# A change to a kernel

A Trainium2 kernel in raw Bass. Each change is traced through the code before it is run; then its result is given, and at the end why.

## The inputs

From the reference program:

~~~python
kernel_name = 'mk_decoder_postln_d2_seqx_r8_2d2056'
~~~

The reference program's inputs, by name, type and shape:

~~~text
x: float32 [2, 512, 128]
ctx_768: float32 [2, 77, 96]
mask_BxS_bf1: bool [2, 512]
mask_BxS2_bf1: bool [2, 77]
L0_attn_w_attn: float32 [128, 384]
L0_attn_w_proj: float32 [128, 128]
L0_xattn_Wq: float32 [128, 128]
L0_xattn_Wk: float32 [96, 128]
L0_xattn_Wv: float32 [96, 128]
L0_xattn_W_film_in: float32 [128, 256]
L0_xattn_b_film_in: float32 [256]
L0_xattn_W_film_out: float32 [128, 256]
L0_xattn_b_film_out: float32 [256]
L0_xattn_g_norm_in: float32 [128]
L0_xattn_b_norm_in: float32 [128]
L0_xattn_g_norm_out: float32 [128]
L0_xattn_b_norm_out: float32 [128]
L0_xattn_g_ffn: float32 [128]
L0_xattn_b_ffn: float32 [128]
L0_xattn_W1: float32 [128, 512]
L0_xattn_b1: float32 [512]
L0_xattn_W2: float32 [512, 128]
L0_xattn_b2: float32 [128]
L0_xattn_log_dt: float32 [128]
L0_xattn_A_re: float32 [128, 64]
L0_xattn_A_im: float32 [128, 64]
L0_xattn_C_re: float32 [128, 64]
L0_xattn_C_im: float32 [128, 64]
L0_xattn_D_skip: float32 [128]
L0_xattn_mod_gate: float32 []
L0_ffn_sim_matrix: float32 [128, 16]
L0_ffn_gates: float32 [16]
L0_ffn_q_proj: float32 [16, 128, 64]
L0_ffn_k_proj: float32 [16, 128, 64]
L0_ffn_v_proj: float32 [16, 128, 64]
L0_ffn_o_proj: float32 [16, 64, 128]
L1_attn_Wq: float32 [64, 128]
L1_attn_Wk: float32 [64, 128]
L1_attn_Wv: float32 [64, 128]
L1_attn_Qc: float32 [8, 64, 64]
L1_attn_Vc: float32 [8, 64, 128]
L1_attn_Wa_w: float32 [512, 128]
L1_attn_Wa_b: float32 [512]
L1_attn_Wo: float32 [128, 1024]
L1_attn_gamma: float32 [128]
L1_attn_beta: float32 [128]
L1_xattn_Wq: float32 [128, 128]
L1_xattn_bq: float32 [128]
L1_xattn_Wk: float32 [96, 128]
L1_xattn_bk: float32 [128]
L1_xattn_Wv: float32 [96, 128]
L1_xattn_bv: float32 [128]
L1_xattn_Wo: float32 [128, 128]
L1_xattn_bo: float32 [128]
L1_ffn_Wg: float32 [128, 16]
L1_ffn_W1: float32 [16, 128, 256]
L1_ffn_b1: float32 [16, 256]
L1_ffn_W11: float32 [16, 128, 256]
L1_ffn_b11: float32 [16, 256]
L1_ffn_W2: float32 [16, 256, 128]
L1_ffn_b2: float32 [16, 128]
L1_ffn_Ws1: float32 [128, 512]
L1_ffn_bs1: float32 [512]
L1_ffn_Ws11: float32 [128, 512]
L1_ffn_bs11: float32 [512]
L1_ffn_Ws2: float32 [512, 128]
L1_ffn_bs2: float32 [128]
~~~

## The kernel

This version passes the check below. Parts that the changes do not touch are left out, as marked.

~~~python
from contextlib import ExitStack
import numpy as np
import concourse.bass as bass
from concourse import mybir
F32 = mybir.dt.float32
BF16 = mybir.dt.bfloat16
U8 = mybir.dt.uint8
U32 = mybir.dt.uint32
ALU = mybir.AluOpType
ACT = mybir.ActivationFunctionType
AX = mybir.AxisListType
P = 128
B, T, C = 2, 512, 128
NT = B * T // P
HT = NT // B
BANKS = 8
F32R = mybir.dt.float32r
VERY_LOW = -3.0e38
def spread(ap, axis, shape):
    return ap.unsqueeze(axis).broadcast_to(shape)
# ... lines 21 to 24 left out
        ins = pe.matmul(out, weights[w], data[d], start=(start and n == 0),
                        stop=(stop and n == 2), **kw)
    return ins
def load_exp_and_log(act):
    act.preload_act_table_set("natural_log_exp_and_others")
class Steps:
    def __init__(self, eng, sem, start):
        self.eng, self.sem, self.n = eng, sem, start
    def mark(self, ins):
        ins.then_inc(self.sem, 1)
        self.n += 1
    def wait(self):
        self.eng.wait_ge(self.sem, self.n)
    def __call__(self, ins):
        self.mark(ins)
        self.wait()
class Slot:
    def __init__(self, ps, filled, drained, use):
        self.ps, self.filled, self.drained, self.use = ps, filled, drained, use
    def claim(self, pe):
        if self.use > 1:
            pe.wait_ge(self.drained, self.use - 1)
    def ready(self, eng):
        eng.wait_ge(self.filled, self.use)
    def taken(self, eng):
        eng.wait_ge(self.drained, self.use)
class Ring:
    def __init__(self, core):
        self.core, self.uses = core, [0] * BANKS
    def plan(self, names, banks):
        out, at = {}, 0
        for name in names:
            k = banks[at % len(banks)]
            at += 1
            self.uses[k] += 1
            out[name] = Slot(self.core.bank[k], self.core.filled[k], self.core.drained[k], self.uses[k])
        return out
class Core:
    def __init__(self, nc, ctx, io):
# ... lines 64 to 66 left out
        self.filled = [self.sem(f"bank{k}_filled") for k in range(BANKS)]
        self.drained = [self.sem(f"bank{k}_drained") for k in range(BANKS)]
        self.ring = Ring(self)
# ... lines 70 to 76 left out
    def sem(self, name):
        return self.ctx.enter_context(self.nc.semaphore(name))
# ... lines 79 to 88 left out
    def issue_loads(self, sp):
        for group, dst, src in self.to_load:
            sp.dma_start(dst, src).then_inc(self.loaded[group][0], 16)
        self.to_load = []
    def wait_loaded(self, eng, *groups):
        for g in groups:
            sem, n = self.loaded[g]
            eng.wait_ge(sem, n)
class Norm:
    def __init__(self, core):
        self.core = core
# ... lines 100 to 102 left out
        self.mean_var = core.tile("norm_mean_var", [P, 2, HT, 2])
        self.var = core.tile("norm_var", [P, 2, HT])
        self.log = core.tile("norm_log", [P, 2, HT])
# ... lines 106 to 112 stand in the diff
        for i in range(HT):
            step.mark(dve.bn_stats(self.stats[:, k, i], src[:, i]))
        step.wait()
        for i in range(HT):
            step.mark(dve.bn_aggr(self.mean_var[:, k, i], self.stats[:, k, i]))
        step.wait()
        dve.tensor_scalar(var, self.mean_var[:, k, :, 1], eps, None, ALU.add).then_inc(self.variance_ready, 1)
        dve.wait_ge(self.root_ready, self.on_dve)
        step(dve.tensor_tensor(square, root, root, ALU.mult))
# ... lines 122 to 129 stand in the diff
        act.wait_ge(self.variance_ready, self.on_act)
        step(act.activation(self.log[:, k], self.var[:, k], ACT.Ln))
        act.activation(self.root[:, k], self.log[:, k], ACT.Exp, scale=-0.5).then_inc(self.root_ready, 1)
KEPT = ("ident", "rows", "cols", "head_of", "ctxT")
# ... lines 134 to 136 left out
    plan = [("lin", "ident", None, F32, None)]
# ... lines 138 to 168 left out
    plan = []
# ... lines 170 to 176 left out
def late(core, plan, group, name, shape=None, dt=F32, src=None):
    src = core.io[name] if src is None else src
# ... lines 179 to 181 left out
    io, plan = core.io, []
# ... lines 183 to 190 left out
    io, plan = core.io, []
# ... lines 192 to 206 left out
        core.loaded[group] = (core.sem(f"{group}_loaded"), n)
    core.to_load += plan
def linear_attention(core, x, out):
    nc = core.nc
    H, D = 16, C // 16
    E = D + 1
    with ExitStack() as ctx:
        def sb(name, shape, dt=F32):
            return core.tile("lin_" + name, shape, dt, ctx)
        def sem(name):
            return ctx.enter_context(nc.semaphore("lin_" + name))
# ... lines 218 to 220 left out
        xT = sb("xT", [P, NT, P])
        qT = sb("qT", [P, NT, P])
# ... lines 223 to 228 left out
        scores = sb("scores", [P, 2, H, P])
# ... lines 230 to 239 left out
        plan = []
# ... lines 241 to 248 left out
        ring = core.ring.plan(plan, range(BANKS - 1))
        running = core.bank[BANKS - 1][:, 0:H * E]
        ones_ready = sem("ones_ready")
# ... lines 252 to 449 left out
NMODE, HD2, G = 64, 32, 77
LA, LB = 32, 16
LT = T // P
ROUND = 12582912.0
SELECTED = -3.3e38
K_TOP = 32
class StateSpaceKernel:
    def __init__(self, core, ctx):
        def sb(name, shape, dt=F32):
            return core.tile("ssk_" + name, shape, dt, ctx)
        def sem(name):
            return ctx.enter_context(core.nc.semaphore("ssk_" + name))
        self.core, self.t = core, core.tiles
# ... lines 463 to 482 left out
    def half(self, n):
        return slice(n * P // 2, (n + 1) * P // 2)
# ... lines 485 to 491 left out
    def exps_and_sines(self, act):
# ... lines 493 to 506 left out
        for n, wave in enumerate(self.wave):
            act.wait_ge(self.near_fraction, n + 1)
            act.activation(wave[:, :, :], wave[:, :, :], ACT.Sin, scale=turn).then_inc(self.near_sines, 1)
    def far_sine(self, act, n):
        angle = self.angle[n][:, :, :]
        act.wait_ge(self.far_fraction_ready, n + 1)
        act.activation(angle, angle, ACT.Sin, scale=float(2 * np.pi)).then_inc(self.far_sines, 1)
    def fraction(self, dve, step, x, whole, offset=None):
# ... lines 515 to 550 left out
        th, sin, half, em, cm, re, im, nr, ni, q = (self.small[n][:, :] for n in (0, 2, 3, 4, 5, 6, 7, 8, 9, 1))
# ... lines 552 to 593 left out
    def multiply(self, pe, slot):
        slot.claim(pe)
        pe.wait_ge(self.near_done, 1)
        pe.wait_ge(self.far_done, 2)
        for d in range(P // 4):
            for j in range(4):
                ins = pe.matmul(slot.ps[32 * j:32 * j + LA, d * LB:(d + 1) * LB], self.far[:, 32 * j + d],
                                self.near[:, 32 * j + d], start=True, stop=True, skip_group_check=True)
        ins.then_inc(slot.filled, 1)
# ... lines 603 to 611 left out
def cross_attention_ssm(core, x, out):
    nc = core.nc
    t = core.tiles
    H = 4
    with ExitStack() as ctx:
        def sb(name, shape, dt=F32):
            return core.tile("xa_" + name, shape, dt, ctx)
        def sem(name):
            return ctx.enter_context(nc.semaphore("xa_" + name))
        ident = t["ident"]
        rows = {n: t["rows"][:, a:b] for n, (a, b) in core.rows.items()}
        bias = {n: t["cols"][:, a:b] for n, (a, b) in core.cols.items()}
        xT = sb("xT", [P, NT, P])
        qT = sb("qT", [P, NT, P])
        x_bias = qT
        k_wide = sb("k_wide", [P, B, H, G])
        v = sb("v", [G, B, P])
        mask_bias = sb("mask_bias", [P, B, G])
        text_weight = sb("text_weight", [P, NT])
        ones = sb("ones", [1, P])
        score = sb("score", [P, 2, H, G])
        left = sb("left", [P, 2, H, G])
        top = sb("top", [P, 2, 4, H, 8])
        prob = sb("prob", [P, 2, H, G])
        total = sb("total", [P, 2, H])
        mean = sb("mean", [P, NT, G])
        meanT = sb("meanT", [G, NT, P])
# ... lines 639 to 669 stand in the diff
        skip_ready = sem("skip_ready")
        part_ready, y_ready = sem("part_ready"), sem("y_ready")
        biased = sem("biased")
        xt_ready = sem("xt_ready")
        h_ready = sem("h_ready")
# ... lines 675 to 680 stand in the diff
                core.issue_loads(sp)
                core.kernel.turn_lags(sp, ring["taps"], lags)
            @block.tensor
            def _(pe):
# ... lines 685 to 689 left out
                s = ring["values"]
                s.claim(pe)
                for b in range(B):
# ... lines 693 to 699 stand in the diff
                        ins = pe.transpose(s.ps[:, i * P:(i + 1) * P], x[:, HT * b + i], ident[:, :])
                    ins.then_inc(s.filled, 1)
                    s.taken(pe)
                    s = ring[f"q{b}"]
# ... lines 704 to 719 stand in the diff
                    s = ring[name]
                    s.claim(pe)
                    for f in range(LT):
                        for l in range(LT):
                            ins = pe.matmul(s.ps[:, f * P:(f + 1) * P], w[:, l, f * P:(f + 1) * P], t["taps"][:, l],
# ... lines 725 to 739 stand in the diff
                    s.taken(pe)
# ... lines 741 to 748 stand in the diff
                    pe.wait_ge(u_ready, b + 1)
                    for name, w in ((f"xr{b}", t["cos_half"]), (f"xi{b}", t["sin_half"])):
                        s = ring[name]
                        s.claim(pe)
                        for f in range(LT):
                            for i in range(LT):
                                ins = pe.matmul(s.ps[:, f * P:(f + 1) * P], w[:, i, f * P:(f + 1) * P],
# ... lines 756 to 784 stand in the diff
                    s.claim(pe)
                    for j in range(4):
                        ring[f"up{b}{j}"].taken(pe)
                    for i in range(HT):
                        for j in range(4):
# ... lines 790 to 796 stand in the diff
            def _(act):
                step = core.steps(act, "act")
                load_exp_and_log(act)
                def move(name, dst, src=None):
                    s = ring[name]
                    s.ready(act)
                    act.copy(dst, s.ps[:, :] if src is None else src(s)).then_inc(s.drained, 1)
                core.norm.act(act, step)
                move("values", v[:, :, :], lambda s: s.ps[0:G, 0:B * P])
# ... lines 806 to 837 stand in the diff
                    s = ring[name]
                    s.ready(act)
# ... lines 840 to 858 stand in the diff
                for _ in range(2 * B - 1):
                    core.norm.act(act, step)
                core.keep("act", step)
# ... lines 862 to 867 stand in the diff
                    step(pool.tensor_scalar(left[:, k], left[:, k], SELECTED, None, ALU.is_equal))
                    pool.tensor_tensor(prob[:, k], left[:, k], prob[:, k], ALU.mult).then_inc(weighed, 1)
                def average(g):
                    k = g % 2
                    pool.wait_ge(total_ready, g + 1)
# ... lines 873 to 913 stand in the diff
                step = core.steps(dve, "dve")
                core.wait_loaded(dve, "xa")
                def norm_in(b):
                    core.norm.dve(dve, step, x[:, half(b)], u[:, half(b)])
                    step.wait()
                    step(dve.tensor_tensor(u[:, half(b)], u[:, half(b)], spread(rows["g_in"], 1, [P, HT, P]),
                                           ALU.mult))
                    dve.tensor_tensor(u[:, half(b)], u[:, half(b)], spread(rows["b_in"], 1, [P, HT, P]),
                                      ALU.add).then_inc(normed, 1)
                def select(g):
# ... lines 924 to 929 stand in the diff
                    for r in range(K_TOP // 8):
                        src = left if r else score
                        for hh in range(H):
                            if r:
                                dve.wait_ge(step.sem, step.n - (H - 1))
# ... lines 935 to 953 stand in the diff
                        ring["kernel_re"].taken(dve)
                        ring["kernel_im"].taken(dve)
# ... lines 956 to 967 stand in the diff
                    s.ready(dve)
                    dve.wait_ge(skip_ready, b + 1)
                    dve.tensor_tensor(xt[:, hb], s.ps[:, :].rearrange("p (i d) -> p i d", i=HT), xt[:, hb],
# ... lines 971 to 984 stand in the diff
                    s.ready(dve)
                    dve.wait_ge(biased, b + 1)
                    dve.tensor_tensor(xt[:, hb], s.ps[:, :].rearrange("p (i c) -> p i c", i=HT), u[:, hb],
                                      ALU.add).then_inc(s.drained, 1)
                    s.taken(dve)
                    core.norm.dve(dve, step, xt[:, hb], xt[:, hb])
                    step.wait()
                    step(dve.tensor_tensor(xt[:, hb], xt[:, hb], spread(rows["g_out"], 1, [P, HT, P]), ALU.mult))
# ... lines 993 to 999 stand in the diff
                    dve.tensor_tensor(k_wide[:, b], spread(s.ps[:, b * G:(b + 1) * G], 1, [P, H, G]),
# ... lines 1001 to 1023 stand in the diff
                step.wait()
                core.keep("dve", step)
NE, HD = 16, 64
def expert_attention(core, x, out):
    nc = core.nc
    t = core.tiles
    with ExitStack() as ctx:
        def sb(name, shape, dt=F32):
            return core.tile("ea_" + name, shape, dt, ctx)
        def sem(name):
            return ctx.enter_context(nc.semaphore("ea_" + name))
        ident = t["ident"]
        rows = {n: t["rows"][:, a:b] for n, (a, b) in core.rows.items()}
        xT = sb("xT", [P, NT, P])
        square = sb("square", [P, NT, P])
        sim_square = sb("sim_square", [P, NE])
        ones = sb("ones", [P, P])
# ... lines 1041 to 1047 left out
        gate = sb("gate", [P, NT, NE])
# ... lines 1049 to 1059 left out
        qT, kT = sb("qT", [HD, NT, P]), sb("kT", [HD, NT, P])
        v2 = sb("v2", [P, NT, 2, HD])
        top = sb("top", [P, NT])
        total = sb("total", [P, NT])
        prob = sb("prob", [P, 2, HT * P])
# ... lines 1065 to 1068 left out
        plan = ["size"]
# ... lines 1070 to 1080 left out
        ring = core.ring.plan(plan, range(4, BANKS))
# ... lines 1082 to 1087 left out
        shifted, exps = sem("shifted"), sem("exps")
# ... lines 1089 to 1093 left out
        def half(b):
            return slice(HT * b, HT * b + HT)
        with nc.Block() as block:
# ... lines 1097 to 1100 left out
            def _(pe):
# ... lines 1102 to 1105 left out
                pe.matmul(s.ps[:, 0:NE], ones[:, :], sim_square[:, :], start=True, stop=True).then_inc(s.filled, 1)
# ... lines 1107 to 1369 left out
NH, HC, HV = 8, 64, 128
NP = NH // 2
# ... lines 1372 to 1374 left out
BEFORE, WHOLE, AFTER, OWN, NSC = 0, NB, NB + 1, 2 * NB + 1, 3 * NB + 1
# ... lines 1376 to 1379 left out
        def sb(name, shape, dt=F32):
            return core.tile("ga_" + name, shape, dt, ctx)
        def sem(name):
            return ctx.enter_context(nc.semaphore("ga_" + name))
        ident = t["ident"]
        rows = {n: t["rows"][:, a:b] for n, (a, b) in core.rows.items()}
        xn = sb("xn", [P, NT, P])
        xT = sb("xT", [P, NT, P])
# ... lines 1388 to 1393 left out
        ones = sb("ones", [P, P])
# ... lines 1395 to 1404 left out
        scale_log, scale = two("scale_log", NP, NSC), sb("scale", [P, 3, NP, NSC])
        k_rows = two("k_rows", NP, P)
        scores = two("scores", 2, NP, P)
# ... lines 1408 to 1413 left out
        plan = ["vw"]
# ... lines 1415 to 1426 left out
        for stage, g in order():
            plan += [f"{n}_{g}" for n in stage_banks[stage] if not (n == "st" and g % HT == HT - 1)]
        ring = core.ring.plan(plan, range(BANKS))
        xn_ready = sem("xn_ready")
        ones_ready = sem("ones_ready")
# ... lines 1432 to 1445 left out
        def half(b):
            return slice(HT * b, HT * b + HT)
# ... lines 1448 to 1651 left out
                def back(g):
                    k = g % 2
                    s = ring[f"mix_{g}"]
                    s.ready(act)
                    if g >= 2:
                        ring[f"y_{g - 2}"].ready(act)
                    act.copy(mixed[:, k], s.ps[:, :].rearrange("p (h c) -> p h c", h=NP)).then_inc(s.drained, 1)
                    if g % HT < HT - 1:
                        act.wait_ge(state_ready, (NP - 1) * (carried(g) + 1))
                        ring[f"st_{g}"].taken(act)
                        if g == 0:
                            act.wait_ge(zeroed, 3)
                        for n in range(2):
                            act.copy(state_blocks[own(n), (g + 1) % 2, :, own(n)], state[own(n), (g + 1) % 2]
                                     ).then_inc(blocks_ready, 1)
# ... lines 1667 to 1804 left out
                def back(g):
                    if g % HT == HT - 1:
                        return
                    s = ring[f"st_{g}"]
                    s.ready(dve)
                    old, new = state[:, g % 2], state[:, (g + 1) % 2]
                    if g >= 2:
                        dve.wait_ge(blocks_ready, 2 * carried(g - 1))
                    if g % HT > 0:
                        dve.wait_ge(state_ready, (NP - 1) * carried(g))
                        ring[f"st_{g - 1}"].taken(dve)
                    for p in range(NP):
                        part = s.ps[:, p * HC:(p + 1) * HC]
                        if g % HT == 0:
                            ins = dve.tensor_copy(new[:, p], part)
                        else:
                            ins = dve.scalar_tensor_tensor(new[:, p], old[:, p], scale[:, g % 3, p, WHOLE:WHOLE + 1],
                                                           part, ALU.mult, ALU.add)
                        ins.then_inc(state_ready if p < NP - 1 else s.drained, 1)
# ... lines 1824 to 1865 left out
def cross_attention(core, x, out):
    nc = core.nc
    t = core.tiles
    H, D = 16, C // 16
    CLAMP = 10000.0
    AHEAD = 4
    STRIPS, SH = 4, 4
    SW = P // STRIPS
    with ExitStack() as ctx:
        def sb(name, shape, dt=F32):
            return core.tile("ca_" + name, shape, dt, ctx)
        def sem(name):
            return ctx.enter_context(nc.semaphore("ca_" + name))
        ident = t["ident"]
        rows = {n: t["rows"][:, a:b] for n, (a, b) in core.rows.items()}
        bias = {n: t["cols"][:, a:b] for n, (a, b) in core.cols.items()}
        xT = sb("xT", [P, NT, P])
        qT = sb("qT", [P, NT, P])
        keys = sb("keys", [P, B, G])
# ... lines 1885 to 1888 left out
        prob = sb("prob", [P, AHEAD, STRIPS, SH * G])
# ... lines 1890 to 1906 left out
        plan = ["keys", "values", "xT0", "q0", "xT1", "q1"]
        for stage, g in order():
            plan += [f"{n}_{g}" for n in stage_banks[stage]]
        ring = core.ring.plan(plan, range(STRIPS, BANKS))
        core.split_ready = core.sem("split_ready")
        core.high_ready = core.sem("high_ready")
        pads_zeroed, ones_ready = sem("pads_zeroed"), sem("ones_ready")
# ... lines 1914 to 1916 left out
        shifted, exps = sem("shifted"), sem("exps")
        x_bias_ready = sem("x_bias_ready")
        def half(b):
            return slice(HT * b, HT * b + HT)
# ... lines 1921 to 2008 left out
                def exp(g):
                    act.wait_ge(shifted, g + 1)
                    act.activation(prob[:, g % AHEAD], prob[:, g % AHEAD], ACT.Exp).then_inc(exps, 1)
# ... lines 2012 to 2039 left out
                def shift(g):
                    pool.wait_ge(most_ready, g + 1)
                    p = heads(prob[:, g % AHEAD])
                    pool.tensor_tensor(p, p, spread(most[:, g % AHEAD], 2, [P, H, G]), ALU.subtract).then_inc(shifted, 1)
# ... lines 2044 to 2127 left out
HE = 256
NU = NE + 2
# ... lines 2130 to 2137 left out
        def sb(name, shape, dt=F32):
            return core.tile("em_" + name, shape, dt, ctx)
        def sem(name):
            return ctx.enter_context(nc.semaphore("em_" + name))
        ident = t["ident"]
        rows = {n: t["rows"][:, a:b] for n, (a, b) in core.rows.items()}
        b_gate = t["cols"][:, core.cols["b1"][0]:core.cols["bs1"][1]]
        b_up = t["cols"][:, core.cols["b11"][0]:core.cols["bs11"][1]]
        xT = sb("xT", [P, NT, P])
# ... lines 2147 to 2149 left out
        gate = sb("gate", [P, NT, NU])
        total = sb("total", [P, NT])
# ... lines 2152 to 2160 left out
        plan = []
# ... lines 2162 to 2169 left out
        ring = core.ring.plan(plan, range(BANKS))
        shifted, exps = sem("shifted"), sem("exps")
        gate_ready = sem("gate_ready")
        x_bias_ready = sem("x_bias_ready")
        ones_ready = sem("ones_ready")
# ... lines 2175 to 2177 left out
        def half(b):
            return slice(HT * b, HT * b + HT)
# ... lines 2180 to 2388 left out
        core = Core(nc, ctx, io)
        core.norm = Norm(core)
        core.rows, core.cols = places(ROWS, ROW_SIZE, P), places(COLS, COL_SIZE, 1)
        x = [core.tile(f"x{n}", [P, NT, P]) for n in range(2)]
        core.experts = ctx.enter_context(ExitStack())
        core.early = ctx.enter_context(ExitStack())
# ... lines 2395 to 2432 left out
    top = (p < 64)[:, None]
# ... lines 2434 to 2467 left out
    up = [np.concatenate([f["L1_ffn_" + n], f["L1_ffn_" + m].reshape(P, 2, HE).transpose(1, 0, 2)], 0)
          for n, m in (("W1", "Ws1"), ("W11", "Ws11"))]
    a["em_up"] = np.concatenate(up, 2).transpose(1, 0, 2)
    down = np.concatenate([f["L1_ffn_W2"], f["L1_ffn_Ws2"].reshape(2, HE, P)], 0)
    a["em_down"] = down.reshape(NU, 2, P, P).transpose(2, 0, 1, 3)
    return a
def kernel(**inputs):
# ... lines 2475 to 2478 left out
    for name, a in lay_out(inputs).items():
        a = np.ascontiguousarray(a)
        arrays[f"in_{name}"] = a
        io[name] = nc.dram_tensor(f"in_{name}", a.shape, mybir.dt.from_np(a.dtype), kind="ExternalInput").ap()
# ... lines 2483 to 2486 left out
~~~

## The check

Each version is built for the chip and then run in the instruction-level simulator with its race detector on. The run must end, and the outputs must be finite and agree with the reference within bounds. A version can fail by a data race, a semaphore race, a deadlock, NaN or inf, wrong values, a read of memory that it has not written, or a refusal by the build. The simulator fills memory that was never written with NaN and refuses most reads of bytes that still belong to an earlier tile.

## Change 1, to the kernel above

~~~diff
--- before.py
+++ after.py
@@ -106,7 +106,7 @@
         self.root = core.tile("norm_root", [P, 2, HT])
         self.square = core.tile("norm_square", [P, 2, HT])
         self.on_dve = self.on_act = 0
-    def dve(self, dve, step, src, dst, eps=1e-5):
+    def dve(self, dve, step, src, dst, eps=1e-5, ready=None):
         k = self.on_dve % 2
         self.on_dve += 1
         var, root, square = self.var[:, k], self.root[:, k], self.square[:, k]
@@ -122,8 +122,12 @@
         step(dve.scalar_tensor_tensor(square, square, -0.5, var, ALU.mult, ALU.mult))
         step(dve.scalar_tensor_tensor(root, square, 1.5, root, ALU.add, ALU.mult))
         for i in range(HT):
-            step.mark(dve.tensor_scalar(dst[:, i], src[:, i], self.mean_var[:, k, i, 0:1], root[:, i:i + 1],
-                                        ALU.subtract, ALU.mult))
+            ins = dve.tensor_scalar(dst[:, i], src[:, i], self.mean_var[:, k, i, 0:1], root[:, i:i + 1],
+                                    ALU.subtract, ALU.mult)
+            if ready is None:
+                step.mark(ins)
+            else:
+                ins.then_inc(ready, 1)
     def act(self, act, step):
         k = self.on_act % 2
         self.on_act += 1
@@ -639,31 +643,36 @@
         cT = sb("cT", [P, NT, P])
         film = sb("film", [P, NT, 4, P])
         u = sb("u", [P, NT, P])
-        yr, yi = sb("yr", [P, LT, P]), sb("yi", [P, LT, P])
         part = [sb(f"part{n}", [P, LT, P]) for n in range(4)]
+        yr, yi = part[0], part[2]
         xt = sb("xt", [P, NT, P])
         lags = sb("lags", [P, LB, HD2])
         h = sb("h", [P, NT, P])
         hT = xT
         up = sb("up", [P, 4, NT, P])
-        plan = ["keys", "values"]
+        film_const = sb("film_const", [P, 2, 2, P])
+        norm_cols = sb("norm_cols", [P, 2])
+        w1 = sb("w1_scaled", [P, 4 * P])
+        b1 = sb("b1_moved", [P, 4])
+        plan = ["keys", "values", "consts"]
         for b in range(B):
-            plan += [f"xT{b}", f"q{b}"]
-        plan += [f"s{g}" for g in range(NT)] + ["taps", "kernel_re", "kernel_im"]
-        work = {b: {"film": [f"meanT{b}", f"c{b}"] + [f"film{g}" for g in range(HT * b, HT * b + HT)],
-                    "forth": [f"xr{b}", f"xi{b}"], "back": [f"y{b}"],
+            plan += [f"xT{b}", f"q{b}"] + [f"s{g}" for g in range(HT * b, HT * b + HT)]
+        plan += ["taps", "norm_cols", "b1", "kernel_re", "kernel_im"]
+        work = {b: {"mean": [f"meanT{b}"], "film": [f"c{b}"] + [f"film{g}" for g in range(HT * b, HT * b + HT)],
+                    "forth": [f"xr{b}", f"xi{b}"], "back": [f"y{b}"], "back_end": [],
                     "up": [f"hT{b}"] + [f"up{b}{j}" for j in range(4)], "down": [f"down{b}"]} for b in range(B)}
-        order = [("film", 0), ("forth", 0), ("back", 0), ("film", 1), ("forth", 1), ("up", 0), ("back", 1),
-                 ("down", 0), ("up", 1), ("down", 1)]
+        order = [("mean", 0), ("film", 0), ("forth", 0), ("mean", 1), ("back", 0), ("film", 1), ("back_end", 0),
+                 ("forth", 1), ("up", 0), ("back", 1), ("back_end", 1), ("down", 0), ("up", 1), ("down", 1)]
         for stage, b in order:
             plan += work[b][stage]
         ring = core.ring.plan(plan, range(BANKS))
-        consts_ready = sem("consts_ready")
-        shifted = sem("shifted")
+        consts_ready, ones_ready = sem("consts_ready"), sem("ones_ready")
+        selected, shifted = sem("selected"), sem("shifted")
         exps = sem("exps")
         mean_ready = sem("mean_ready")
         weighed, total_ready = sem("weighed"), sem("total_ready")
-        film_ready = sem("film_ready")
+        w1_ready = sem("w1_ready")
+        carried_ready = sem("carried_ready")
         normed = sem("normed")
         u_ready = sem("u_ready")
         x_bias_ready = sem("x_bias_ready")
@@ -675,6 +684,9 @@
         up_ready = sem("up_ready")
         def half(b):
             return slice(HT * b, HT * b + HT)
+        def filmed(eng, b):
+            for g in range(HT * b, HT * b + HT):
+                ring[f"film{g}"].taken(eng)
         with nc.Block() as block:
             @block.sync
             def _(sp):
@@ -693,7 +705,11 @@
                     ins = pe.matmul(s.ps[0:G, b * P:(b + 1) * P], t["ctxT"][:, b], t["xa_wv"][:, :], start=True,
                                     stop=True)
                 ins.then_inc(s.filled, 1)
-                for b in range(B):
+                pe.wait_ge(ones_ready, 1)
+                s = ring["consts"]
+                s.claim(pe)
+                pe.matmul(s.ps[:, :], ones[:, :], t["film_bias"][:, :], start=True, stop=True).then_inc(s.filled, 1)
+                def scores(b):
                     s = ring[f"xT{b}"]
                     s.claim(pe)
                     for i in range(HT):
@@ -704,16 +720,31 @@
                     s.claim(pe)
                     pe.matmul(s.ps[:, :], t["xa_wq"][:, :], xT[:, half(b)], start=True,
                               stop=True).then_inc(s.filled, 1)
-                ring["keys"].taken(pe)
-                pe.wait_ge(consts_ready, 2)
-                for g in range(NT):
-                    if g % HT == 0:
-                        ring[f"q{g // HT}"].taken(pe)
-                    s = ring[f"s{g}"]
-                    s.claim(pe)
-                    pe.matmul(s.ps[:, 0:H * G], qT[:, g], k_wide[:, g // HT], start=True,
-                              stop=True).then_inc(s.filled, 1)
+                    s.taken(pe)
+                    if b == 0:
+                        ring["keys"].taken(pe)
+                        pe.wait_ge(consts_ready, 1)
+                    for g in range(HT * b, HT * b + HT):
+                        s = ring[f"s{g}"]
+                        s.claim(pe)
+                        pe.matmul(s.ps[:, 0:H * G], qT[:, g], k_wide[:, g // HT], start=True,
+                                  stop=True).then_inc(s.filled, 1)
+                for b in range(B):
+                    scores(b)
                 core.kernel.multiply(pe, ring["taps"])
+                s = ring["norm_cols"]
+                s.claim(pe)
+                for n, name in enumerate(("g_ffn", "b_ffn")):
+                    ins = pe.matmul(s.ps[:, n:n + 1], rows[name][0:1, :], ones[:, 0:1], start=True, stop=True,
+                                    skip_group_check=True)
+                ins.then_inc(s.filled, 1)
+                s.taken(pe)
+                s = ring["b1"]
+                s.claim(pe)
+                for j in range(4):
+                    ins = pe.matmul(s.ps[:, j:j + 1], t["xa_w1"][:, j * P:(j + 1) * P], norm_cols[:, 1:2], start=True,
+                                    stop=True, skip_group_check=True)
+                ins.then_inc(s.filled, 1)
                 core.wait_loaded(pe, "kernel_dft")
                 pe.wait_ge(core.kernel.taps_in, 16)
                 for name, w in (("kernel_re", t["cos_lag"]), ("kernel_im", t["sin_lag"])):
@@ -725,15 +756,15 @@
                                             start=(l == 0), stop=(l == LT - 1), skip_group_check=True)
                     ins.then_inc(s.filled, 1)
                 ring["values"].taken(pe)
-                pe.wait_ge(consts_ready, 5)
-                def film_of(b):
+                def mean_of(b):
                     s = ring[f"meanT{b}"]
                     s.claim(pe)
                     for i in range(HT):
                         pe.wait_ge(mean_ready, HT * b + i + 1)
                         ins = pe.transpose(s.ps[0:G, i * P:(i + 1) * P], mean[:, HT * b + i], ident[:, :])
                     ins.then_inc(s.filled, 1)
-                    s.taken(pe)
+                def film_of(b):
+                    ring[f"meanT{b}"].taken(pe)
                     s = ring[f"c{b}"]
                     s.claim(pe)
                     pe.matmul(s.ps[:, :], v[:, b], meanT[:, half(b)], start=True, stop=True).then_inc(s.filled, 1)
@@ -741,8 +772,7 @@
                     for g in range(HT * b, HT * b + HT):
                         s = ring[f"film{g}"]
                         s.claim(pe)
-                        pe.matmul(s.ps[:, :], cT[:, g], t["xa_wfilm"][:, :], start=True, stop=False)
-                        pe.matmul(s.ps[:, :], ones[:, :], t["film_bias"][:, :], start=False,
+                        pe.matmul(s.ps[:, :], cT[:, g], t["xa_wfilm"][:, :], start=True,
                                   stop=True).then_inc(s.filled, 1)
                 def forth(b):
                     core.wait_loaded(pe, "dft")
@@ -756,29 +786,35 @@
                                                 u[:, HT * b + i], start=(i == 0), stop=(i == LT - 1),
                                                 skip_group_check=True)
                         ins.then_inc(s.filled, 1)
-                def back(b):
-                    pe.wait_ge(y_ready, 2 * b + 2)
+                def back(b, lags_of=range(LT // 2)):
                     s = ring[f"y{b}"]
-                    s.claim(pe)
-                    for l in range(LT):
+                    if lags_of.start == 0:
+                        pe.wait_ge(y_ready, 2 * b + 2)
+                        s.claim(pe)
+                    for l in lags_of:
                         for f in range(LT):
                             for w, src, first in ((t["cos_half"], yr, True), (t["sin_half"], yi, False)):
                                 ins = pe.matmul(s.ps[:, l * P:(l + 1) * P], w[:, f, l * P:(l + 1) * P], src[:, f],
                                                 start=(f == 0 and first), stop=(f == LT - 1 and not first),
                                                 skip_group_check=True)
-                    ins.then_inc(s.filled, 1)
+                    if lags_of.stop == LT:
+                        ins.then_inc(s.filled, 1)
+                def back_end(b):
+                    back(b, range(LT // 2, LT))
                 def up_of(b):
-                    pe.wait_ge(h_ready, b + 1)
+                    pe.wait_ge(h_ready, HT * (b + 1))
                     s = ring[f"hT{b}"]
                     s.claim(pe)
                     for i in range(HT):
                         ins = pe.transpose(s.ps[:, i * P:(i + 1) * P], h[:, HT * b + i], ident[:, :])
                     ins.then_inc(s.filled, 1)
                     s.taken(pe)
+                    if b == 0:
+                        pe.wait_ge(w1_ready, 1)
                     for j in range(4):
                         s = ring[f"up{b}{j}"]
                         s.claim(pe)
-                        pe.matmul(s.ps[:, :], t["xa_w1"][:, j * P:(j + 1) * P], hT[:, half(b)], start=True,
+                        pe.matmul(s.ps[:, :], w1[:, j * P:(j + 1) * P], hT[:, half(b)], start=True,
                                   stop=True).then_inc(s.filled, 1)
                 def down(b):
                     s = ring[f"down{b}"]
@@ -790,7 +826,8 @@
                             ins = pe.matmul(s.ps[:, i * P:(i + 1) * P], up[:, j, HT * b + i], t["xa_w2"][:, j],
                                             start=(j == 0), stop=(j == 3), skip_group_check=True)
                     ins.then_inc(s.filled, 1)
-                stages = {"film": film_of, "forth": forth, "back": back, "up": up_of, "down": down}
+                stages = {"mean": mean_of, "film": film_of, "forth": forth, "back": back, "back_end": back_end,
+                          "up": up_of, "down": down}
                 for stage, b in order:
                     stages[stage](b)
             @block.scalar
@@ -806,32 +843,24 @@
                 for b in range(B):
                     move(f"xT{b}", xT[:, half(b)])
                     move(f"q{b}", qT[:, half(b)])
-                core.norm.act(act, step)
                 def exp(g):
                     act.wait_ge(shifted, g + 1)
                     act.activation(prob[:, g % 2], prob[:, g % 2], ACT.Exp).then_inc(exps, 1)
                 def context(b):
                     move(f"meanT{b}", meanT[:, half(b)], lambda s: s.ps[0:G, :])
                     move(f"c{b}", cT[:, half(b)])
-                def film_of(b):
-                    for g in range(HT * b, HT * b + HT):
-                        s = ring[f"film{g}"]
-                        s.ready(act)
-                        f = film[:, g].rearrange("p (o k) c -> p o k c", o=2)
-                        p = s.ps[:, :].rearrange("p (o k c) -> p o k c", o=2, k=2)
-                        gate = rows["mod_gate"]
-                        act.activation(f[:, :, 0], p[:, :, 0], ACT.Identity, scale=gate,
-                                       bias=1.0).then_inc(film_ready, 1)
-                        act.activation(f[:, :, 1], p[:, :, 1], ACT.Copy, scale=gate).then_inc(s.drained, 1)
                 def gelu(b):
                     for j in range(4):
                         s = ring[f"up{b}{j}"]
                         s.ready(act)
                         act.activation(up[:, j, half(b)], s.ps[:, :].rearrange("p (i t) -> p i t", i=HT), ACT.Gelu,
-                                       bias=bias["xa_b1"][:, j:j + 1]).then_inc(s.drained, 1)
-                exp(0)
-                exp(1)
+                                       bias=b1[:, j:j + 1]).then_inc(s.drained, 1)
+                for g in range(2):
+                    exp(g)
                 move("taps", lags[:, :, :], lambda s: s.ps[:, :].rearrange("p (d b) -> p b d", b=LB))
+                move("norm_cols", norm_cols[:, :], lambda s: s.ps[:, 0:2])
+                ring["norm_cols"].taken(act)
+                act.mul(w1[:, :], t["xa_w1"][:, :], norm_cols[:, 0:1]).then_inc(w1_ready, 1)
                 exp(2)
                 exp(3)
                 for name in ("kernel_re", "kernel_im"):
@@ -840,19 +869,18 @@
                     act.mul(t[name][:, :, :], s.ps[:, :].rearrange("p (f d) -> p f d", f=LT),
                             1.0 / T).then_inc(s.drained, 1)
                 exp(4)
+                core.norm.act(act, step)
                 context(0)
-                exp(5)
-                film_of(0)
-                exp(6)
-                exp(7)
+                for g in range(5, NT):
+                    exp(g)
                 context(1)
                 core.norm.act(act, step)
-                film_of(1)
                 move("hT0", hT[:, half(0)])
+                ring["b1"].taken(act)
+                gelu(0)
+                load_exp_and_log(act)
                 core.norm.act(act, step)
-                gelu(0)
                 move("hT1", hT[:, half(1)])
-                load_exp_and_log(act)
                 core.norm.act(act, step)
                 gelu(1)
                 load_exp_and_log(act)
@@ -862,6 +890,13 @@
             @block.gpsimd
             def _(pool):
                 step = core.steps(pool, "pool")
+                def shift(g):
+                    k = g % 2
+                    pool.wait_ge(selected, g + 1)
+                    if g >= 2:
+                        pool.wait_ge(mean_ready, g - 1)
+                    pool.tensor_tensor(prob[:, k], score[:, k], spread(top[:, k, 0, :, 0], 2, [P, H, G]),
+                                       ALU.subtract).then_inc(shifted, 1)
                 def weigh(g):
                     k = g % 2
                     pool.wait_ge(exps, g + 1)
@@ -873,41 +908,42 @@
                     step(pool.tensor_tensor(prob[:, k], prob[:, k], spread(total[:, k], 2, [P, H, G]), ALU.mult))
                     step(pool.tensor_tensor(prob[:, k, 0:2], prob[:, k, 0:2], prob[:, k, 2:4], ALU.add))
                     pool.tensor_tensor(mean[:, g], prob[:, k, 0], prob[:, k, 1], ALU.add).then_inc(mean_ready, 1)
-                def modulate(b):
+                def scale(b):
                     hb = half(b)
-                    ring[f"film{HT * b + HT - 1}"].taken(pool)
-                    pool.wait_ge(film_ready, HT * b + HT)
+                    filmed(pool, b)
                     pool.wait_ge(normed, b + 1)
                     step(pool.tensor_tensor(u[:, hb], u[:, hb], film[:, hb, 0], ALU.mult))
                     pool.tensor_tensor(u[:, hb], u[:, hb], film[:, hb, 1], ALU.add).then_inc(u_ready, 1)
+                def skip(b):
+                    hb = half(b)
                     pool.wait_ge(u_ready, b + 1)
                     pool.tensor_tensor(xt[:, hb], u[:, hb], spread(rows["d_skip"], 1, [P, HT, P]),
                                        ALU.mult).then_inc(skip_ready, 1)
-                def combine(b):
-                    if b:
-                        ring[f"y{b - 1}"].ready(pool)
-                    pool.wait_ge(part_ready, 2 * b + 2)
-                    pool.tensor_tensor(yr[:, :], part[0][:, :], part[1][:, :], ALU.subtract).then_inc(y_ready, 1)
-                    ring[f"xr{b}"].taken(pool)
-                    ring[f"xi{b}"].taken(pool)
-                    pool.tensor_tensor(yi[:, :], part[2][:, :], part[3][:, :], ALU.add).then_inc(y_ready, 1)
+                    filmed(pool, b)
+                    pool.tensor_tensor(film[:, hb, 3], film[:, hb, 3], x[:, hb], ALU.add).then_inc(carried_ready, 1)
                 def add_bias(b):
                     pool.wait_ge(xt_ready, b + 1)
+                    ring[f"xr{b}"].ready(pool)
+                    ring[f"xi{b}"].ready(pool)
                     pool.tensor_tensor(u[:, half(b)], xt[:, half(b)], spread(rows["xa_b2"], 1, [P, HT, P]),
                                        ALU.add).then_inc(biased, 1)
+                shift(0)
                 for g in range(NT):
                     weigh(g)
+                    if g == 5:
+                        scale(0)
+                    if g + 1 < NT:
+                        shift(g + 1)
                     average(g)
                     if g == 5:
-                        modulate(0)
-                combine(0)
-                modulate(1)
-                add_bias(0)
-                combine(1)
+                        skip(0)
+                skip(1)
+                ring["s7"].taken(pool)
                 for b in range(B):
                     pool.tensor_tensor(x_bias[:, half(b)], x[:, half(b)], spread(rows["b_out"], 1, [P, HT, P]),
                                        ALU.add).then_inc(x_bias_ready, 1)
-                add_bias(1)
+                for b in range(B):
+                    add_bias(b)
                 core.keep("pool", step)
             @block.vector
             def _(dve):
@@ -924,6 +960,8 @@
                     k = g % 2
                     s = ring[f"s{g}"]
                     s.ready(dve)
+                    if g >= 2:
+                        dve.wait_ge(shifted, g - 1)
                     dve.tensor_tensor(score[:, k], s.ps[:, 0:H * G].rearrange("p (h g) -> p h g", h=H),
                                       spread(mask_bias[:, g // HT], 1, [P, H, G]), ALU.add).then_inc(s.drained, 1)
                     s.taken(dve)
@@ -935,19 +973,35 @@
                             step.mark(dve.max(top[:, k, r, hh], src[:, k, hh]))
                         for hh in range(H):
                             dve.wait_ge(step.sem, step.n - (H - 1))
-                            step.mark(dve.match_replace(left[:, k, hh], top[:, k, r, hh], src[:, k, hh], SELECTED))
-                    step.wait()
-                    if g >= 2:
-                        dve.wait_ge(mean_ready, g - 1)
-                    dve.tensor_tensor(prob[:, k], score[:, k], spread(top[:, k, 0, :, 0], 2, [P, H, G]),
-                                      ALU.subtract).then_inc(shifted, 1)
+                            ins = dve.match_replace(left[:, k, hh], top[:, k, r, hh], src[:, k, hh], SELECTED)
+                            if r == K_TOP // 8 - 1 and hh == H - 1:
+                                dve.wait_ge(step.sem, step.n)
+                                ins.then_inc(selected, 1)
+                            else:
+                                step.mark(ins)
                 def invert(g):
                     k = g % 2
                     dve.wait_ge(weighed, g + 1)
+                    if g >= 2:
+                        dve.wait_ge(mean_ready, g - 1)
                     step(dve.tensor_reduce(total[:, k], prob[:, k], AX.X, ALU.add))
                     step(dve.reciprocal(total[:, k], total[:, k]))
                     dve.tensor_scalar(total[:, k], total[:, k], text_weight[:, g:g + 1], None,
                                       ALU.mult).then_inc(total_ready, 1)
+                def film_of(b):
+                    for g in range(HT * b, HT * b + HT):
+                        s = ring[f"film{g}"]
+                        s.ready(dve)
+                        dve.scalar_tensor_tensor(film[:, g].rearrange("p k c -> p (k c)"), s.ps[:, :],
+                                                 rows["mod_gate"],
+                                                 film_const[:, :, :, :].rearrange("p o k c -> p (o k c)"),
+                                                 ALU.mult, ALU.add).then_inc(s.drained, 1)
+                def scale(b):
+                    hb = half(b)
+                    filmed(dve, b)
+                    dve.wait_ge(normed, b + 1)
+                    step(dve.tensor_tensor(u[:, hb], u[:, hb], film[:, hb, 0], ALU.mult))
+                    dve.tensor_tensor(u[:, hb], u[:, hb], film[:, hb, 1], ALU.add).then_inc(u_ready, 1)
                 def multiply(b):
                     kr, ki = t["kernel_re"], t["kernel_im"]
                     if b == 0:
@@ -956,12 +1010,19 @@
                     xr, xi = ring[f"xr{b}"], ring[f"xi{b}"]
                     xr.ready(dve)
                     xi.ready(dve)
+                    if b:
+                        ring[f"y{b - 1}"].ready(dve)
                     for n, (a, kk, sig) in enumerate(((xr, kr, part_ready), (xi, ki, part_ready),
                                                       (xr, ki, xr.drained), (xi, kr, xi.drained))):
-                        if b and n % 2 == 0:
-                            dve.wait_ge(y_ready, n // 2 + 1)
                         dve.tensor_tensor(part[n][:, :], a.ps[:, :].rearrange("p (f d) -> p f d", f=LT),
                                           kk[:, :, :], ALU.mult).then_inc(sig, 1)
+                def combine(b):
+                    dve.wait_ge(part_ready, 2 * b + 2)
+                    dve.tensor_tensor(yr[:, :], part[0][:, :], part[1][:, :], ALU.subtract).then_inc(y_ready, 1)
+                    ring[f"xr{b}"].taken(dve)
+                    ring[f"xi{b}"].taken(dve)
+                    dve.tensor_tensor(yi[:, :], part[2][:, :], part[3][:, :], ALU.add).then_inc(y_ready, 1)
+                    dve.wait_ge(y_ready, 2 * b + 2)
                 def modulate(b):
                     hb = half(b)
                     s = ring[f"y{b}"]
@@ -971,14 +1032,10 @@
                                       ALU.add).then_inc(s.drained, 1)
                     s.taken(dve)
                     step(dve.tensor_tensor(xt[:, hb], xt[:, hb], film[:, hb, 2], ALU.mult))
-                    step(dve.tensor_tensor(xt[:, hb], xt[:, hb], film[:, hb, 3], ALU.add))
-                    dve.tensor_tensor(xt[:, hb], xt[:, hb], x[:, hb], ALU.add).then_inc(xt_ready, 1)
+                    dve.wait_ge(carried_ready, b + 1)
+                    dve.tensor_tensor(xt[:, hb], xt[:, hb], film[:, hb, 3], ALU.add).then_inc(xt_ready, 1)
                     dve.wait_ge(xt_ready, b + 1)
-                    core.norm.dve(dve, step, xt[:, hb], h[:, hb])
-                    step.wait()
-                    step(dve.tensor_tensor(h[:, hb], h[:, hb], spread(rows["g_ffn"], 1, [P, HT, P]), ALU.mult))
-                    dve.tensor_tensor(h[:, hb], h[:, hb], spread(rows["b_ffn"], 1, [P, HT, P]),
-                                      ALU.add).then_inc(h_ready, 1)
+                    core.norm.dve(dve, step, xt[:, hb], h[:, hb], ready=h_ready)
                 def finish(b):
                     hb = half(b)
                     s = ring[f"down{b}"]
@@ -993,7 +1050,7 @@
                     dve.wait_ge(x_bias_ready, b + 1)
                     step(dve.tensor_tensor(xt[:, hb], xt[:, hb], x_bias[:, hb], ALU.add))
                     core.norm.dve(dve, step, xt[:, hb], out[:, hb])
-                norm_in(0)
+                dve.memset(ones[:, :], 1.0).then_inc(ones_ready, 1)
                 s = ring["keys"]
                 s.ready(dve)
                 for b in range(B):
@@ -1001,23 +1058,42 @@
                                       spread(t["head4_of"][:, :], 2, [P, H, G]), ALU.mult
                                       ).then_inc(consts_ready if b else s.drained, 1)
                 step(dve.tensor_copy(mask_bias[:, :, :], t["mask_ctx"][:, :, :]))
-                dve.tensor_scalar(mask_bias[:, :, :], mask_bias[:, :, :], 1.0, -VERY_LOW, ALU.subtract,
-                                  ALU.mult).then_inc(consts_ready, 1)
+                step.mark(dve.tensor_scalar(mask_bias[:, :, :], mask_bias[:, :, :], 1.0, -VERY_LOW, ALU.subtract,
+                                            ALU.mult))
                 step(dve.tensor_copy(text_weight[:, :], t["mask_text"][:, :]))
-                dve.tensor_scalar(text_weight[:, :], text_weight[:, :], 1.0 / H, None,
-                                  ALU.mult).then_inc(consts_ready, 1)
-                dve.memset(ones[:, :], 1.0).then_inc(consts_ready, 1)
-                dve.memset(total[:, :, :], 0.0).then_inc(consts_ready, 1)
-                dve.wait_ge(consts_ready, 5)
-                norm_in(1)
+                step.mark(dve.tensor_scalar(text_weight[:, :], text_weight[:, :], 1.0 / H, None, ALU.mult))
+                step.mark(dve.memset(total[:, :, :], 0.0))
+                s = ring["consts"]
+                s.ready(dve)
+                const = s.ps[:, :].rearrange("p (o k c) -> p o k c", o=2, k=2)
+                step.mark(dve.tensor_scalar(film_const[:, :, 0], const[:, :, 0], rows["mod_gate"], 1.0, ALU.mult,
+                                            ALU.add))
+                dve.tensor_scalar(film_const[:, :, 1], const[:, :, 1], rows["mod_gate"], None, ALU.mult
+                                  ).then_inc(s.drained, 1)
+                s.taken(dve)
+                norm_in(0)
+                step.wait()
                 select(0)
                 for g in range(NT):
                     if g + 1 < NT:
                         select(g + 1)
+                    if g == 2:
+                        s = ring["b1"]
+                        s.ready(dve)
+                        dve.tensor_tensor(b1[:, :], s.ps[:, 0:4], bias["xa_b1"], ALU.add).then_inc(s.drained, 1)
+                    if g == NT - 1:
+                        multiply(0)
                     invert(g)
-                multiply(0)
+                    if g == 3:
+                        norm_in(1)
+                    if g == 4:
+                        film_of(0)
+                combine(0)
+                film_of(1)
+                scale(1)
                 modulate(0)
                 multiply(1)
+                combine(1)
                 modulate(1)
                 finish(0)
                 finish(1)
~~~

### Trace

1. Hunks in order.
 - `Norm.dve` gains `ready`; its last HT instructions then increment that semaphore instead of `step`.
 - Buffers: `yr, yi` alias `part[0], part[2]`; `film_const`, `norm_cols`, `w1`, `b1` are new. The plan gains `consts`, `norm_cols`, `b1`, places the `s{g}` after each half's `q{b}`, and splits the stages (`mean`, `back_end`).
 - Semaphores: `ones_ready`, `selected`, `w1_ready`, `carried_ready` are new; `film_ready` goes.
 - PE: consts matmul, `scores(b)`, norm_cols and b1 matmuls, `mean_of`/`film_of`, one matmul per film tile, `back` in two pieces, `h_ready` counted in HT.
 - ACT: film work leaves, `w1` scaling arrives, the norms move.
 - Pool: `shift`, `scale`, `skip` arrive; `combine` leaves.
 - DVE: `selected`, `film_of`, `scale`, `combine`, new start-up order, new loop hooks at g = 2, 3, 4, 7.

2. Bank assignment. NT = 1024/128 = 8, HT = 4, and `Ring.plan` takes `banks[at % 8]`, starting at 0. Positions:
 - keys 0, values 1, consts 2, xT0 3, q0 4, s0 to s3 at 5 to 8, xT1 9, q1 10, s4 to s7 at 11 to 14.
 - taps 15, norm_cols 16, b1 17, kernel_re 18, kernel_im 19, meanT0 20, c0 21, film0 to film3 at 22 to 25.
 
 Modulo 8: s3 bank 0, s4 bank 3, s5 bank 4, s6 bank 5, s7 bank 6, taps 7, norm_cols 0, b1 1, kernel_re 2, kernel_im 3, meanT0 4, c0 5, film0 6, film1 7, film2 0, film3 1.

3. Norm pairing. DVE runs norm_in(0), norm_in(1), modulate(0), modulate(1) and two norms in each `finish`: 8. ACT runs one at the top, one before `context(0)`, one after `context(1)`, one after `gelu(0)`, one after `hT1`, then `range(2 * B - 1)` = 3: 8. `h_ready` receives 4 per half, and PE waits for `HT * (b + 1)`, 4 then 8. The counts agree.

4. Start-up. Can the consts path hang? DVE first issues `dve.memset(ones[:, :], 1.0).then_inc(ones_ready, 1)`. PE waits on 1, fills consts, and DVE drains it before `norm_in(0)`. ACT's first norm then proceeds, followed by values, xT0, q0, xT1, q1. PE's q1 claims bank 2 after consts is drained. `consts_ready` now has one increment, from the second `k_wide` write, and PE waits for 1, which also protects keys' bank 0 before s3 claims it. This part runs.

5. First trips of selection. Pool's `shift(0)` waits `selected` 1, and DVE's `select(0)` gives it on the last match_replace after waiting on `step`. DVE g = 0: select(1), then invert(0) waits `weighed` 1, which needs exp(0), which needs `shifted` 1. At g = 1, select(2) rewrites score[0] and top[0] after `dve.wait_ge(shifted, g - 1)` = 1; left[0] was released by `weighed` 1. Pool's `shift(2)` waits `mean_ready` 1, from average(0) earlier in its own order. These order correctly.

6. DVE g = 2. select(3) drains bank 0, so PE's norm_cols can claim it. ACT moves norm_cols after taps, whose bank 7 was freed by select(2). PE then fills b1 in bank 1, freed by xT1's move, and DVE reads it. The `b1` wait closes because select(3) precedes it on DVE.

7. DVE g = 3. select(4) drains bank 3, letting PE claim kernel_im. ACT passes exp(2), exp(3), kernel_re, kernel_im, exp(4) (`shifted` 5 from pool's shift(4), whose `selected` 5 is already given), and reaches its second norm. `norm_in(1)` on DVE therefore completes.

8. DVE g = 4. The order is select(5), invert(4), then `if g == 4: film_of(0)`. select(5) drains s5, so bank 4 is free and PE's `mean_of(0)` claims it; `mean_ready` reaches 4 through average(3). ACT's `context(0)` moves meanT0. PE enters `film_of(0)`: `ring[f"meanT{b}"].taken(pe)` passes, then `s = ring[f"c{b}"]` and `s.claim(pe)`.

9. What does that claim need? c0 is position 21, bank 5, whose previous holder is s6 (position 13). `claim` is `pe.wait_ge(self.drained, self.use - 1)`, so every use through s6 must be drained. The only drain of s6 is in `select(6)`, the score addition ending `.then_inc(s.drained, 1)`. DVE issues `select(g + 1)` with g = 5 for it, which is after the g = 4 trip.

10. Where is DVE meanwhile? In `film_of(0)`, at `s.ready(dve)` for film0: `eng.wait_ge(self.filled, self.use)` on bank 6. That use is filled only by the PE matmul `cT[:, g], t["xa_wfilm"]`, which stands after the c0 claim and matmul in PE's stream. So DVE waits for film0, film0 waits behind c0, c0 waits for s6's drain, and that drain is behind DVE's wait.

11. Could another increment break the cycle? Bank 5's `drained` for s0 was counted once by select(0), and c0's threshold is one higher than that. Bank 6's filled count has only s1 and s7 before film0, so it cannot satisfy film0's use either. ACT is inside `context(0)` waiting for c0; pool finishes weigh(4), shift(5) and average(4), then waits in weigh(5) for exp(5), which ACT issues after `context(0)`. No engine can drain s6. Each engine's own instruction stream waits in program order, so nothing later on DVE slips past the blocked semaphore wait.

12. The same shape a second time: film0's bank 6 was s7's (position 14), which select(7) at g = 6 drains. Even with c0 granted, film0's claim would wait beyond the g = 4 trip. The earlier hooks escape because their banks belong to scores already selected; this one does not.

13. Remaining places, briefly. The `yr`/`part[0]` in-place subtract waits `part_ready` 2b + 2. Its `yi` counterpart waits for xr and xi to be drained, covering the products in part[2] and part[3]. The second `multiply` waits `ring["y0"].ready`, which is incremented only after `back_end`, so part[0] and part[2] are not overwritten early. `film[:, hb, 3]` is updated by pool after `filmed(pool, b)`, and DVE waits `carried_ready`. Pool's new operands are in SBUF. No fault is found here that would be met sooner.

14. Weighing. The cycle DVE (film0 filled) to PE (c0 claim) to DVE (select(6)) holds on every schedule, because it follows from bank positions and program order alone. Execution should reach the g = 4 trip and stop there. Forecast: deadlock.

Verdict before the run: it deadlocks (chance of passing: 3 in 100).

### Result

The version deadlocked.

~~~text
DeadlockException: Deadlock detected!
simulate(): machine quiescent with 24 timeline(s) still parked — deadlock:
  core 0 I-1202: parked on SemWait { wait: SyncWait { sync_type: semaphore, id: 113, ant_name: Some("bank5_drained"), wait_mode: sem_ge_imm, wait_value: Some(11), wait_reg: None }, receive_overhead_ns: 29 }
  core 0 I-1490: parked on SemWait { wait: SyncWait { sync_type: semaphore, id: 105, ant_name: Some("bank5_filled"), wait_mode: sem_ge_imm, wait_value: Some(12), wait_reg: None }, receive_overhead_ns: 8 }
[cut]
~~~

## Trying a fix

Steps 9 to 12 found it. I-1202 at bank5_drained 11 is PE's claim for c0, lacking s6's drain; I-1490 at bank5_filled 12 is ACT's move of c0. The rest is cut. film_of(0) must follow select(7) yet precede invert(6), since Pool's scale(0) precedes weigh(6).

~~~diff
--- before.py
+++ after.py
@@ -974,7 +974,9 @@
                         for hh in range(H):
                             dve.wait_ge(step.sem, step.n - (H - 1))
+                            last = r == K_TOP // 8 - 1 and hh == H - 1
+                            if last:
+                                dve.wait_ge(step.sem, step.n)
                             ins = dve.match_replace(left[:, k, hh], top[:, k, r, hh], src[:, k, hh], SELECTED)
-                            if r == K_TOP // 8 - 1 and hh == H - 1:
-                                dve.wait_ge(step.sem, step.n)
+                            if last:
                                 ins.then_inc(selected, 1)
                             else:
@@ -1084,9 +1086,9 @@
                     if g == NT - 1:
                         multiply(0)
+                    if g == NT - 2:
+                        film_of(0)
                     invert(g)
                     if g == 3:
                         norm_in(1)
-                    if g == 4:
-                        film_of(0)
                 combine(0)
                 film_of(1)
~~~

select(6) frees c0, whose move lets exp(5) and weigh(5) run. select(7) then frees film0; film_of(0) feeds scale(0) before invert(6) needs weigh(6). The first hunk puts the wait before the last match_replace; it changes no count and waits only on issued work. Later stages never reached before are the remaining risk, though their bank claims close on paper. Chance of passing: 83 in 100.

The patched version passed the check.

The run confirms that `film_of(0)` between `select(7)` and `invert(6)` breaks the wait cycle, and that the later stages end within bounds; it was not run on a chip. That hunk cures the fault and gives up film work two trips earlier. The first hunk adds order before the last `match_replace` that no message had asked for, and no run tested it alone, so it is not proven. The printed lines show no other place to mend.

## Why change 1 failed

The deciding rule is in the code's `claim` and `ready`: a bank's next fill waits for its previous holder's drain, and an engine that waits for a fill issues nothing after that wait. Before the change ACT read the film banks, so DVE could go on to the later selects. A chip would hang too: the Trainium skill's page on debugging hangs names unsatisfiable semaphore waits as a cause.

The trace in hindsight. The forecast of a deadlock was right, and steps 8 to 10 decided it. One clause is false and one is loose. Step 12 says that the earlier hooks' banks belong to scores already selected, but b1's bank 1 was last xT1's, as step 6 says, and kernel_re's bank 2 was q1's, both drained by ACT. Step 5 says that `selected` comes on the last `match_replace` after waiting on `step`. That holds only of the wait for `step.n - (H - 1)`; in the failing version `dve.wait_ge(step.sem, step.n)` stands after that instruction. The forecast rests on neither. Step 11 counts within this plan; the printed use of c0, third on bank 5 here, implies nine earlier uses.

The result settles the c0 wait. Step 12's second block, film0 on bank 6 behind s7, was not reached in the failing version; the patched version respects it by placing `film_of(0)` after `select(7)`. Step 13's later stages were first reached in the patched version, which passed. Steps 4, 6 and 7 take it from left-out lines that keys is filled and that `near_done`, `far_done` and `taps_in` arrive; the cycle itself rests on printed lines.

To carry over. When a consumer loop gains a blocking wait for a later stage's PSUM result, list the previous holder of every bank that the filling engine claims up to that result, the result's own bank included. Check that none of those drains stands after the new wait in the waiting engine's own program order, or depends on something that does.
